# A change to a kernel

A Trainium2 kernel in raw Bass. Each change is traced through the code before it is run; then its result is given, and at the end why.

## The inputs

From the reference program:

~~~python
kernel_name = 'mk_adaln_d1_jaxref_r8_98bcf5'
~~~

The reference program's inputs, by name, type and shape:

~~~text
L0_attn_x: float32 [2, 1024, 128]
L0_attn_c_attn_w: float32 [384, 128]
L0_attn_c_attn_b: float32 [384]
L0_attn_q2l_w: float32 [32, 8]
L0_attn_q2l_b: float32 [32]
L0_attn_kv2l_w: float32 [32, 8]
L0_attn_kv2l_b: float32 [32]
L0_attn_l2o_w: float32 [8, 32]
L0_attn_l2o_b: float32 [8]
L0_attn_wqk_w: float32 [32, 32]
L0_attn_wqk_b: float32 [32]
L0_attn_cproj_w: float32 [128, 128]
L0_attn_cproj_b: float32 [128]
L0_ffn_w_router: float32 [128]
L0_ffn_W1: float32 [128, 512]
L0_ffn_b1: float32 [512]
L0_ffn_W2: float32 [512, 128]
L0_ffn_b2: float32 [128]
L0_c: float32 [2, 128]
L0_wmod: float32 [128, 768]
~~~

## The kernel

This version passes the check below. Parts that the changes do not touch are left out, as marked.

~~~python
from contextlib import ExitStack
import numpy as np
import concourse.bass as bass
from concourse import mybir
F32 = mybir.dt.float32
F32R = mybir.dt.float32r
BF16 = mybir.dt.bfloat16
ACT = mybir.ActivationFunctionType
ALU = mybir.AluOpType
AX = mybir.AxisListType
B, T, C = 2, 1024, 128
H, HD, L = 16, 8, 32
F = 512
KEEP = T // 2
G = 4
NG = H // G
NU = B * NG
# ... lines 18 to 24 stand in the diff
EPS = 1e-5
HALVES = [1, 0]
CHUNKS = [(ph, q, k, max(0, 128 * k - 512 * q), 512 - max(0, 128 * k - 512 * q))
          for ph, q in enumerate(HALVES) for k in range(4 * (q + 1))]
NC = len(CHUNKS)
# ... lines 30 to 33 left out
MAXES = [(ph, i, part, j, max(1, min(G, 512 // max_width(i, part))))
         for ph, q in enumerate(HALVES) for part in range(q, -1, -1) for i in range(4 * q, 4 * q + 4)
         for j in range(0, G, max(1, min(G, 512 // max_width(i, part))))]
NM = len(MAXES)
NM_END = [max(m for m in range(NM) if MAXES[m][0] == ph) + 1 for ph in range(2)]
RING = 3
LAG = 2
# ... lines 41 to 59 stand in the diff
AT = {i: n for n, i in enumerate(BLOCKS)}
FIRST_ROPES = [(0, 1), (1, 1), (1, 0), (0, 0)]
PREP = {(0, 0): ("proj", 0), (0, 1): ("proj", 1), (1, 0): ("proj", 2), (1, 1): ("proj", 3), (2, 0): ("wqk", 0),
        (2, 1): ("proj", 4), (3, 0): ("proj", 5), (4, 0): ("wqk", 1), (4, 1): ("proj", 6), (5, 0): ("proj", 7)}
JOBS = {(NC * (u - 2) + c, p): (*work, u) for u in range(2, NU) for (c, p), work in PREP.items()}
ROPE_STEP = {1: (0, 1), 2: (0, 0), 3: (1, 1), 5: (1, 0)}
# ... lines 66 to 72 stand in the diff
def plan():
    def act_cost(g):
        t, c = divmod(g, NC)
        return (G * CHUNKS[c][4] + STEP_COST + COPY_COST * (c in COPY_STEP) + HIGH_COST * (c in KH_STEP and t + 2 < NU) +
                JOB_COST * sum((g, p) in JOBS for p in range(2)) + sum(LATE_COST + SQRT_COST * (x == ("z", 0)) for x in LATE.get((t, c), ())))
    maxes, turns = {}, {}
    for v, (first, last) in MAX_AT.items():
# ... lines 80 to 83 left out
        for g in range(first, last + 1):
            while items and (g == last or at + cost[items[0]] / 2 < total * sum(act[:g - first + 1]) / sum(act)):
# ... lines 86 to 88 left out
                if m + 1 in NM_END:
                    turns.setdefault(g + 1, []).append(("turn", NM_END.index(m + 1), v))
    steps = []
# ... lines 92 to 98 stand in the diff
            order += mine[:share] + [x for x in rest if x]
            mine = mine[share:]
# ... lines 101 to 117 stand in the diff
        def sb(name, shape, dt=F32):
            return ctx.enter_context(nc.sbuf_tensor(name, shape, dt))
        def sem(name):
            return ctx.enter_context(nc.semaphore(name))
        xs = sb("xs", [128, B * NT, C])
        consts = sb("consts", [128, 272])
        ident = consts[:, 0:128]
        bvb = consts[:, 128:256]
        cols = consts[:, 256:272]
        weights = sb("weights", [128, 1024])
        wqk, cpT = weights[:, 0:128], weights[:, 128:256]
        tri = weights[:, 256:384]
# ... lines 130 to 133 left out
        identb = sb("identb", [128, 128], BF16)
        maskb = sb("maskb", [128, 128], BF16)
# ... lines 136 to 140 left out
        bc = sb("bc", [128, 6, B, C])
        modc = sb("modc", [128, 6, B])
        gate = sb("gate", [128, 10, B])
        yb = sb("yb", [128, 4])
# ... lines 145 to 165 left out
        scol = sb("scol", [128, B * NT])
        wsel = sb("wsel", [128, B * NT])
# ... lines 168 to 172 left out
        late, _ = sb("late", [128, 2 * G * T]), sb("late2", [128, 2 * G * T])
# ... lines 174 to 177 left out
        wqkvT, blockd = extra[:, 770:1154], extra[:, 1154:1282]
        diag = extra[:, 1282:2818].rearrange("p (r b c) -> p r b c", r=6, b=B)
        wraw = extra[0:SR, 2818:3330].rearrange("p (k m) -> p k m", k=4)
        m8 = extra[:, 3330:3458]
        first_w = extra[:, 3715:3907].rearrange("p (a m) -> p a m", a=2)
        l2oT, kvrep, kvb = extra[0:L, 3458:3586], extra[0:L, 3586:3714], extra[0:L, 3714:3715]
# ... lines 184 to 186 left out
        yT = extra[:, 0:1024].rearrange("p (s n) -> p s n", s=2)
        z2 = extra[:, 2050:4098].rearrange("p (t c) -> p t c", c=C)
        res = [extra[:, n:n + 512].rearrange("p (t c) -> p t c", c=C) for n in (1024, 4098)]
        h2T, srow = late[:, 0:2048], late[:, 2048:4096]
        eqm = late[:, 5120:6144]
        proc = late[:, 6144:8192].rearrange("p (t c) -> p t c", c=C)
        actT = parts[:].bitcast(F32).rearrange("p k n -> p (k n)").rearrange("p (s f n) -> p s f n", s=2, f=FT)
        before = [rope[:, n // 2, :].bitcast(BF16)[:, T * (n % 2):T * (n % 2) + T] for n in range(4)] + \
                 [tables[:].bitcast(BF16)[:, T * n:T * n + T] for n in range(4)]
# ... lines 196 to 201 stand in the diff
            return (first_ev, proj_count(0, n)) if u == 0 else (proj_ev, proj_count(u, n) - 8)
        def roped(u, a, half):
            if u == 0:
# ... lines 205 to 211 left out
        x_in = [sem(f"x_in{i}") for i in range(QD)]
        mod_in, qkv_in, attn_in, ffn_in, const_in = (sem(n) for n in (
            "mod_in", "qkv_in", "attn_in", "ffn_in", "const_in"))
        memsets = sem("memsets")
        first_ev, first_rope, pool_gates = (sem(n) for n in ("first_ev", "first_rope", "pool_gates"))
        silu_e, silu_done, mod_mm = (sem(n) for n in ("silu_e", "silu_done", "mod_mm"))
        gates_done, gao_done, diag_done, bc_mm, bc_done = (sem(n) for n in (
            "gates_done", "gao_done", "diag_done", "bc_mm", "bc_done"))
        m8_mm, m8_done, yb_mm, yb_done, wo_mm, wo_done = (sem(n) for n in (
            "m8_mm", "m8_done", "yb_mm", "yb_done", "wo_mm", "wo_done"))
        dve_step = sem("dve_step")
        stats, std_done, zn_done, zn_tr, hT_done = (sem(n) for n in (
            "stats", "std_done", "zn_done", "zn_tr", "hT_done"))
        qk_mm, qkH_done, qkL_done, v_mm, v_done = (sem(n) for n in (
            "qk_mm", "qkH_done", "qkL_done", "v_mm", "v_done"))
        wsplit_done, xadd_done, w2g_done = (sem(n) for n in ("wsplit_done", "xadd_done", "w2g_done"))
        q8_out, s8_in = [sem(f"q8_out{b}") for b in range(B)], sem("s8_in")
        proj_mm, proj_ev, rope_done, rope_step = (sem(n) for n in ("proj_mm", "proj_ev", "rope_done", "rope_step"))
        wqk_mm, qH_done, qL_done, kH_done, kL_done = (sem(n) for n in (
            "wqk_mm", "qH_done", "qL_done", "kH_done", "kL_done"))
        keys_in, queries_in = ([sem(f"{name}{h}") for h in range(2)] for name in ("keys_in", "queries_in"))
        q_staged, k_staged = ([sem(f"{name}{h}") for h in range(2)] for name in ("q_staged", "k_staged"))
        row_in, vu_done = [sem(f"row_in{h}") for h in range(2)], sem("vu_done")
        key_ones, first_s8 = sem("key_ones"), [sem(f"first_s8{h}") for h in range(2)]
        first_mm, first_high = sem("first_mm"), sem("first_high")
        max_mm, max_done, nm_step, nm_done, nm_tr, nmT_done = (sem(n) for n in (
            "max_mm", "max_done", "nm_step", "nm_done", "nm_tr", "nmT_done"))
        score_mm, exp_done, sel_done, pv_mm, o_done = (sem(n) for n in (
            "score_mm", "exp_done", "sel_done", "pv_mm", "o_done"))
        o_tr, ynat_done, yT_mm, yT_done, x1_mm, x1_done = (sem(n) for n in (
# ... lines 242 to 249 stand in the diff
        scratch = nc.dram_tensor("q8_scratch", [128, 4, B * T], F32, kind="Internal").ap()
        staged = nc.dram_tensor("operands", [2, 2, 2, SR, G * 512], F32, kind="Internal").ap()
        block = ctx.enter_context(nc.Block())
        CA, SA, CB, SBC, GA, GAO, GB, GBC, GBS, GB2 = range(10)
        ROWS = [GA, GAO, GB, GBC, GBS, GB2]
        BQ, BK, QB, QRB, KB, KRB, WB, LOB, CPB, B2 = range(10)
# ... lines 256 to 258 left out
        def _(sp):
# ... lines 260 to 276 left out
            def stage(u, a, half):
# ... lines 278 to 283 left out
                rows = staged[u % 2, a, half].rearrange("(s l) (j n) -> s (l j) n", s=3, j=G)
# ... lines 285 to 287 left out
            def load_keys(u, half):
                sp.wait_ge(k_staged[half], 32 * (u + 1))
                if u >= 2:
                    sp.wait_ge(score_mm, 2 * (NC * (u - 2) + LAST[HALVES.index(half)] + 1))
                sp.dma_start(stack[u % 2][0:SR, 1, half].bitcast(F32).rearrange("p j n -> p (j n)"),
                             staged[u % 2, 1, half]).then_inc(keys_in[half], 16)
            def load_first_queries(u, half):
                sp.wait_ge(q_staged[half], 32 * (u + 1))
                sp.dma_start(stack[u % 2][0:SR, 0, half].bitcast(F32).rearrange("p j n -> p (j n)"),
                             staged[u % 2, 0, half]).then_inc(queries_in[half], 16)
# ... lines 298 to 314 left out
            for u in range(1, NU):
                for half in HALVES:
# ... lines 317 to 327 stand in the diff
                sp.wait_ge(fin_done, 4 * (k + 1))
                sp.dma_start(od[:, 4 * i:4 * i + 4, :], proc[:, 4 * i:4 * i + 4, :]).then_inc(out_done, 16)
            sp.wait_ge(out_done, 16 * QD)
        @block.scalar
        def _(act):
            act.dma_start(extra[:, 0:770], d["mod"]).then_inc(mod_in, 16)
            act.dma_start(extra[:, 770:1282], d["qkv"]).then_inc(qkv_in, 16)
            act.dma_start(first_w.rearrange("p a m -> p (a m)"), d["first"]).then_inc(qkv_in, 16)
            act.dma_start(wraw, d["wlat"]).then_inc(attn_in, 16)
            act.dma_start(weights[:], d["weights"]).then_inc(attn_in, 16)
            act.dma_start(extra[0:L, 3458:3715], d["vmap"]).then_inc(attn_in, 16)
            act.wait_ge(mod_in, 16)
            nc.scalar.activation(sig[:, 0:B], cT, ACT.Exp, scale=-1.0).then_inc(silu_e, 1)
# ... lines 341 to 348 left out
            def first_rows(half, a):
                act.wait_ge(first_mm, 2 * (1 - half) + (a if half else 1 - a) + 1)
                nc.scalar.activation(s8[:, a, 512 * half:512 * half + 512], ps[0:SR, FIRST_BANK[half][a], :], ACT.Identity,
                                     bias=cols[0:SR, FIRST_BIAS + a:FIRST_BIAS + a + 1]).then_inc(first_high, 1)
# ... lines 353 to 373 left out
                nc.scalar.activation(rope_tile(u, a, half, rot), ps[:, BANK["proj", n, u], :], ACT.Identity,
                                     bias=bias).then_inc(proj_ev, 1)
# ... lines 376 to 382 left out
            def k_high(u, half):
                act.wait_ge(*roped(u, 1, half))
                if u >= 1:
                    act.wait_ge(k_staged[half], 32 * u)
                nc.scalar.copy(parts[:, 2, 512 * half:512 * half + 512],
                               rope_tile(u, 1, half, 0)).then_inc(kH_done, 1)
            def exps(t, c, pair):
                _, q, k, off, w = CHUNKS[c]
# ... lines 391 to 415 left out
            def o_copy(t, ph):
                q = HALVES[ph]
                act.wait_ge(pv_mm, NC * t + LAST[ph] + 1)
                if t >= 1:
                    act.wait_ge(o_tr, 2 * (t - 1) + ph + 1)
                nc.scalar.copy(oc[:, q], O).then_inc(o_done, 1)
            def gelu(k, f):
# ... lines 423 to 431 left out
            def late(kind, k):
# ... lines 433 to 439 left out
                if kind == "yT":
# ... lines 441 to 443 left out
                    nc.scalar.copy(yT[:, s, :], ps[:, LATE_BANK["yT"][k], :]).then_inc(yT_done, 1)
# ... lines 445 to 451 left out
                elif kind == "zT":
                    act.wait_ge(zT_mm, k + 1)
                    act.wait_ge(score_mm, 2 * NC * (NU - 1))
                    nc.scalar.activation(h2T[:, n5], ps[:, LATE_BANK["zT"][k], :], ACT.Identity,
                                         bias=gate[:, SBC, b:b + 1], scale=gate[:, CB, b:b + 1]).then_inc(h2T_done, 1)
                elif kind == "router":
# ... lines 458 to 471 stand in the diff
                nc.scalar.copy(bc[:].rearrange("p r b c -> p (r b c)")[:, 512 * n:512 * n + 512],
                               ps[:, BANK["rows", n, 0], :]).then_inc(bc_done, 1)
# ... lines 474 to 485 left out
            qk_high(1, 0)
            qk_high(1, 1)
# ... lines 488 to 512 stand in the diff
            for t in range(NU):
                for c in range(NC):
# ... lines 515 to 526 stand in the diff
                        elif kind == "wqk":
                            q_high(u, n)
                        elif kind == "turn":
# ... lines 530 to 540 left out
        def _(pool):
            nc.gpsimd.memset(stack[0][SR:SR + 2, 1].bitcast(F32), 1.0).then_inc(key_ones, 1)
            def rotate(u, a, half):
                for rot, table in ((0, cosT), (1, sinT)):
                    pool.wait_ge(*evicted(u, PROJ.index((a, half, rot))))
                    r = rope_tile(u, a, half, rot)
                    nc.gpsimd.tensor_tensor(r, r, table[:, 512 * half:512 * half + 512], ALU.mult).then_inc(rope_step, 1)
                pool.wait_ge(rope_step, 2 * roped(u, a, half)[1])
                plain, rotated = (rope_tile(u, a, half, rot) for rot in range(2))
                nc.gpsimd.tensor_tensor(plain, plain, rotated, ALU.add).then_inc(rope_done, 1)
# ... lines 551 to 576 left out
            def gates():
                steps = [0]
                def then(ins):
                    steps[0] += 1
                    ins.then_inc(pool_gates, 1)
                    pool.wait_ge(pool_gates, steps[0])
# ... lines 583 to 628 left out
        def _(dve):
            chain = [0]
            def then(ins):
                chain[0] += 1
                ins.then_inc(dve_step, 1)
                dve.wait_ge(dve_step, chain[0])
# ... lines 635 to 672 left out
            def qk_low(i, a):
                dve.wait_ge(qkH_done, 2 * AT[i] + a + 1)
                n = slice(512 * i, 512 * i + 512)
                nc.vector.scalar_tensor_tensor(out=q8[:, 2 * a + 1, n], in0=ps[:, QK_BANK[i][a], :],
                                               scalar=cols[:, BQ + a:BQ + a + 1], in1=q8[:, 2 * a, n].bitcast(F32),
                                               op0=ALU.add, op1=ALU.subtract).then_inc(qkL_done, 1)
            def v_copy(i):
                dve.wait_ge(v_mm, AT[i] + 1)
                nc.vector.tensor_tensor(vnat[:, 4 * i:4 * i + 4, :],
                                        ps[:, V_BANK[i], :].rearrange("p (t c) -> p t c", c=C),
                                        bvb.rearrange("p (o c) -> p o c", o=1).to_broadcast([128, 4, C]),
                                        ALU.add).then_inc(v_done, 1)
# ... lines 685 to 691 left out
            nc.vector.tensor_scalar(wqk, wqk, float(L) ** -0.5, None, ALU.mult).then_inc(wsplit_done, 1)
            nc.vector.tensor_scalar(bqk[:], cols[:, WB:WB + 1], float(L) ** -0.5, None,
                                    ALU.mult).then_inc(wsplit_done, 1)
            def first_low(half, a):
                dve.wait_ge(first_high, 2 * (1 - half) + (a if half else 1 - a) + 1)
                low = s8[32:64, a, 512 * half:512 * half + 512]
                nc.vector.scalar_tensor_tensor(out=low, in0=ps[32:64, FIRST_BANK[half][a], :],
                                               scalar=cols[32:64, FIRST_BIAS + a:FIRST_BIAS + a + 1],
                                               in1=low.bitcast(F32), op0=ALU.add,
# ... lines 701 to 713 stand in the diff
                dve.wait_ge(wo_mm, 1)
                dve.wait_ge(bc_done, 3)
                for b in range(B):
                    ins = nc.vector.tensor_tensor(woT[:, b, :], ps[:, BANK["wo", 0, 0], 0:128], bc[:, 0, b, :], ALU.mult)
                ins.then_inc(wo_done, 1)
            def q_low(u, ph):
# ... lines 720 to 722 left out
                nc.vector.scalar_tensor_tensor(out=parts[:, 1, n], in0=ps[:, BANK["wqk", ph, u], :],
                                               scalar=bqk[:, 0:1], in1=parts[:, 0, n].bitcast(F32),
                                               op0=ALU.add, op1=ALU.subtract).then_inc(qL_done, 1)
            def row_max(v, m):
                _, i, part, j, heads = MAXES[m]
# ... lines 728 to 732 left out
            def row_minima(v, ph):
                half, n = HALVES[ph], 2 * v + ph
                dve.wait_ge(max_done, NM * v + NM_END[ph])
# ... lines 736 to 744 left out
            def load_values(v):
                b, g = v // NG, v % NG
                if v >= 2:
                    dve.wait_ge(pv_mm, NC * (v - 1))
# ... lines 749 to 752 left out
            def norm(t, ph):
# ... lines 754 to 758 left out
                t0 = NT * b + 4 * q
                nc.vector.tensor_tensor(
                    ynat[:, t0:t0 + 4, G * HD * g:G * HD * (g + 1)].rearrange("p t (j e) -> p t j e", e=HD),
# ... lines 762 to 794 stand in the diff
            def late(kind, k):
                s = k % 2
                if kind == "compare":
                    compare(k)
                elif kind == "rank":
                    n = slice(NT * k, NT * k + NT)
                    dve.wait_ge(sig_done, k + 1)
# ... lines 802 to 808 stand in the diff
                    i = ORDER[k]
                    dve.wait_ge(x1_mm, k + 1)
# ... lines 811 to 813 left out
                    dve.wait_ge(xadd_done, B)
                    nc.vector.tensor_tensor(xs[:, 4 * i:4 * i + 4, :],
                                            ps[:, LATE_BANK["x1"][k], :].rearrange("p (t c) -> p t c", c=C),
                                            xs[:, 4 * i:4 * i + 4, :], ALU.add).then_inc(x1_done, 1)
                    dve.wait_ge(x1_done, k + 1)
                    norm_stats(i, stats2)
# ... lines 820 to 826 stand in the diff
                                            ps[:, LATE_BANK["f2"][k], :].rearrange("p (t c) -> p t c", c=C),
                                            bc[:, 5, i // 2:i // 2 + 1, :].to_broadcast([128, 4, C]),
# ... lines 829 to 841 stand in the diff
            def rotate_first(a, half):
                for rot, table in ((0, cosT), (1, sinT)):
                    i = PROJ.index((a, half, rot))
                    dve.wait_ge(proj_mm, proj_count(0, i))
                    nc.vector.scalar_tensor_tensor(out=rope_tile(0, a, half, rot), in0=ps[:, BANK["proj", i, 0], :],
                                                   scalar=cols[:, QB + 2 * a + rot:QB + 2 * a + rot + 1],
                                                   in1=table[:, 512 * half:512 * half + 512], op0=ALU.add,
                                                   op1=ALU.mult).then_inc(first_ev, 1)
                dve.wait_ge(first_ev, 2 * FIRST_ROPES.index((a, half)) + 2)
                nc.vector.tensor_tensor(rope_tile(0, a, half, 0), rope_tile(0, a, half, 0), rope_tile(0, a, half, 1),
                                        ALU.add).then_inc(first_rope, 1)
            def k_low_first(half):
                dve.wait_ge(kH_done, HALVES.index(half) + 1)
# ... lines 855 to 863 left out
            dve.wait_ge(x_in[2], 16)
            norm_stats(2, stats)
# ... lines 866 to 875 stand in the diff
            normalise_first(2)
            parts_out(0)
            rotate_first(1, 0)
            rotate_first(0, 0)
            k_low_first(0)
            normalise_first(3)
# ... lines 882 to 891 stand in the diff
                    row_max(u, n)
                    if n + 1 in NM_END:
                        row_minima(u, NM_END.index(n + 1))
# ... lines 895 to 919 left out
        def _(pe):
            mm = nc.tensor.matmul
# ... lines 922 to 944 left out
            def first_rows(half, a):
                pe.wait_ge(hT_done, AT[half] + 1)
# ... lines 947 to 962 stand in the diff
            def bank_free(kind, n, u, bank=None):
                bank = BANK[kind, n, u] if bank is None else bank
                content_read(bank)
                last[bank] = (kind, n, u)
                return ps[:, bank, :]
            def content_read(bank):
                if bank in last:
# ... lines 970 to 979 left out
                        pe.wait_ge(v_done, AT[m] + 1)
                    elif before_kind == "mod":
# ... lines 982 to 987 stand in the diff
                        pe.wait_ge(bc_done, m + 1)
                    elif before_kind == "wo":
# ... lines 990 to 1003 left out
                    elif before_kind == "router":
                        pe.wait_ge(srow_done, m + 1)
                    elif before_kind == "compare":
                        pe.wait_ge(scol_done, m + 1)
                    elif before_kind == "rank":
                        pe.wait_ge(wsel_done, m + 1)
                    elif before_kind == "f1":
                        pe.wait_ge(gelu_done, m + 1)
# ... lines 1012 to 1023 left out
                mm(bank_free("wqk", ph, u), wqk, rope_tile(u, 0, half, 0),
                   start=True, stop=True).then_inc(wqk_mm, 1)
# ... lines 1026 to 1043 left out
            def turn(v, ph):
# ... lines 1045 to 1049 left out
            def scores(t, c, pair):
                _, q, k, off, w = CHUNKS[c]
# ... lines 1052 to 1059 left out
            def values(t, c):
# ... lines 1061 to 1063 left out
                else:
                    pe.wait_ge(exp_done, 2 * NC * t + 2 * c + 2)
# ... lines 1066 to 1071 left out
            def norm(t, ph):
# ... lines 1073 to 1078 left out
            def first_layer(n):
                k, f = n // FT, n % FT
                i = ORDER[k]
                mm(bank_free("f1", n, 0, bank=F1_BANK[k][f]), w1[:, 128 * f:128 * f + 128],
                   h2T[:, 512 * i:512 * i + 512], start=True, stop=True).then_inc(f1_mm, 1)
            def late(kind, k):
                if kind == "f1":
                    first_layer(k)
                    return
                if kind in ("gelu", "sqrt"):
                    return
# ... lines 1090 to 1096 stand in the diff
                if kind == "yT":
                    pe.wait_ge(ynat_done, 2 * (NG * b + NG - 1) + HALVES.index(i % 2) + 1)
                    for n in range(4):
# ... lines 1100 to 1117 left out
                elif kind == "router":
                    pe.wait_ge(h2T_done, k + 1)
# ... lines 1120 to 1128 stand in the diff
                    bank = ps[:, LATE_BANK["x1"][k], :]
                    for n in range(4):
                        ins = mm(bank[:, 128 * n:128 * n + 128], h2T[:, 512 * i + 128 * n:512 * i + 128 * n + 128],
                                 gate_diag[b], start=False, stop=True, skip_group_check=True)
                    ins.then_inc(res_mm, 1)
                elif kind == "f2":
# ... lines 1135 to 1146 stand in the diff
                                     start=(j == 0), stop=(j == NT - 1))
                    ins.then_inc(rank_mm, 1)
            pe.wait_ge(const_in, 16)
            modulation()
            transposes(1)
            pe.wait_ge(qkv_in, 32)
# ... lines 1153 to 1158 stand in the diff
            project(0, 4)
            project(0, 5)
# ... lines 1161 to 1177 stand in the diff
                elif kind == "turn":
                    turn(u, n)
                elif kind == "wqk":
                    map_q(u, n)
                elif kind == "rows":
                    rows(n)
                elif kind == "wo":
# ... lines 1185 to 1191 stand in the diff
                    pe.wait_ge(key_ones, t + 1)
                for c in range(NC):
                    if c in (0, LAST[0] + 1):
                        pe.wait_ge(row_in[HALVES[CHUNKS[c][0]]], 16 * (t + 1))
# ... lines 1196 to 1223 left out
def lay_out(i):
    f = {k: np.asarray(v) for k, v in i.items()}
    cols = np.zeros((128, 16), np.float32)
# ... lines 1227 to 1234 left out
    cols[:, 7] = np.tile(f["L0_attn_l2o_b"], H)
# ... lines 1236 to 1238 left out
    for a in range(2):
        cols[0:SR, 14 + a] = np.tile(bcn[C * a:C * a + L], 3)
    wlat = np.zeros((3, G, HD, 4, L, G), np.float32)
    wqk = np.zeros((L, G, L, G), np.float32)
# ... lines 1243 to 1253 left out
    tri = (at[None, :] > at[:, None]).astype(np.float32)
    blockd = (at[None, :] // HD == at[:, None] // HD).astype(np.float32)
    return {
# ... lines 1257 to 1261 left out
        "first": np.concatenate([np.tile(wc[C * a:C * a + L].T, (1, 3)) for a in range(2)], 1),
# ... lines 1263 to 1282 left out
~~~

## The check

Each version is built for the chip and then run in the instruction-level simulator with its race detector on. The run must end, and the outputs must be finite and agree with the reference within bounds. A version can fail by a data race, a semaphore race, a deadlock, NaN or inf, wrong values, a read of memory that it has not written, or a refusal by the build. The simulator fills memory that was never written with NaN and refuses most reads of bytes that still belong to an earlier tile.

## Change 1, to the kernel above

~~~diff
--- before.py
+++ after.py
@@ -18,7 +18,6 @@
 NT = T // 128
 QD = B * T // 512
 FT = F // 128
-COMPARES = 3 * NT - 2
 SR = 3 * L
 NEG = -3.0e38
 MASKED = -1.0e30
@@ -41,19 +40,21 @@
 ORDER = [0, 1, 3, 2]
 LATE = {(NU - 2, 0): [("yT", 0)], (NU - 2, 1): [("x1", 0)], (NU - 2, 2): [("yT", 1)], (NU - 2, 3): [("x1", 1)],
         (NU - 2, 6): [("z", 0)], (NU - 2, 8): [("z", 1)],
-        (NU - 1, 0): [("zT", 0)], (NU - 1, 1): [("zT", 1), ("router", 0)], (NU - 1, 2): [("router", 1)],
-        (NU - 1, 3): [("compare", 0)],
-        (NU - 1, 4): [(kind, n) for n in range(2 * FT) for kind in ("f1", "gelu")],
-        (NU - 1, 6): [("f2", 0)], (NU - 1, 8): [("f2", 1)], (NU - 1, 9): [("weights", 0), ("rank", 0)],
-        (NU - 1, 10): [("fin", 0), ("fin", 1)]}
-TAIL = [("values", NC - 2), ("yT", 2), ("values", NC - 1), ("norm", 1), ("sqrt", 0), ("x1", 2), ("yT", 3),
-        ("z", 2), ("x1", 3), ("zT", 2), ("z", 3), ("router", 2), ("f1", 8), ("zT", 3), ("f1", 9), ("gelu", 8),
-        ("router", 3), ("f1", 10), ("compare", 1), ("gelu", 9), ("f1", 11), ("gelu", 10), ("res", 2), ("res", 3),
-        ("f1", 12), ("gelu", 11), ("f1", 13), ("gelu", 12), ("f1", 14), ("gelu", 13), ("f1", 15), ("gelu", 14),
-        ("f2", 2), ("gelu", 15), ("weights", 1), ("rank", 1), ("fin", 2), ("f2", 3), ("fin", 3)]
-LATE_BANK = {"yT": (4, 4, 4, 5), "x1": (5, 5, 0, 1), "zT": (7, 7, 4, 5), "router": (4, 4, 7, 4),
-             "compare": (7,) * 2, "rank": (5,) * 2, "f2": (5, 7, 4, 7)}
-F1_BANK = ((4, 5, 7, 4), (5, 7, 4, 5), (2, 3, 6, 5), (2, 3, 6, 5))
+        (NU - 1, 0): [("zT", 0)], (NU - 1, 2): [("zT", 1), ("router", 0)], (NU - 1, 3): [("router", 1)],
+        (NU - 1, 4): [("compare", 0)] + [(kind, n) for n in range(2 * FT) for kind in ("f1", "gelu")] + [("f2", 0)],
+        (NU - 1, 6): [("f2", 1)], (NU - 1, 7): [("weights", 0), ("rank", 0)], (NU - 1, 8): [("fin", 0), ("fin", 1)],
+        (NU - 1, 11): [("yT", 2)]}
+TAIL = [("values", NC - 2), ("x1", 2), ("values", NC - 1), ("sqrt", 0), ("norm", 1), ("z", 2), ("yT", 3), ("x1", 3),
+        ("zT", 2), ("router", 2), ("z", 3), ("f1", 8), ("compare", 1), ("f1", 9), ("f1", 10), ("zT", 3), ("f1", 11),
+        ("router", 3), ("compare", 2), ("gelu", 8), ("res", 2), ("f1", 12), ("gelu", 9), ("f1", 13), ("gelu", 10),
+        ("f1", 14), ("gelu", 11), ("f1", 15), ("res", 3), ("f2", 2), ("gelu", 12), ("gelu", 13), ("gelu", 14),
+        ("gelu", 15), ("weights", 1), ("rank", 1), ("fin", 2), ("f2", 3), ("fin", 3)]
+COMPARE = [(0, range(NT), (0, T)), (1, range(NT // 2, NT), (T // 2, T)), (1, range(NT // 2), (0, T))]
+COMPARED = [sum(n <= m for n in (0, 1, 1)) for m in range(B)]
+LATE_BANK = {"yT": (4, 4, 4, 4), "x1": (5, 5, 5, 1), "zT": (7, 7, 0, 3), "router": (4, 4, 2, 0),
+             "compare": (7, 2, 2), "rank": (4, 4), "f2": (4, 7, 2, 0)}
+LAST_BANK = 7
+F1_BANK = ((4, 5, 7, 4), (5, 7, 4, 5), (6, 7, 4, 3), (6, 7, 4, 3))
 PROJ = [(a, half, rot) for a in range(2) for half in HALVES for rot in range(2)]
 FIRST_PROJ = [0, 1, 4, 5, 6, 7, 2, 3]
 BLOCKS = [1, 0, 2, 3]
@@ -66,7 +67,7 @@
 KH_STEP = {5: 1, 7: 0}
 KL_STEP = {6: 1, 8: 0}
 NM_PRE = NM_END[0] + 4
-MAX_AT = {0: (0, 2), 1: (3, NC - 1), **{v: (NC * (v - 1) + 1, NC * v - 1) for v in range(2, NU)}}
+MAX_AT = {0: (0, 2), 1: (2, NC - 1), **{v: (NC * (v - 1) + 1, NC * v - 1) for v in range(2, NU)}}
 STEP_COST, COPY_COST, HIGH_COST, JOB_COST, LATE_COST, MAX_COST = 400, 600, 600, 650, 800, 90
 SQRT_COST = 2600
 COPY_STEP = [(LAST[ph] + LAG + 1) % NC for ph in range(2)]
@@ -92,7 +93,7 @@
     for g in range(NC * NU):
         t, c = divmod(g, NC)
         mine, order = list(maxes.get(g, ())), []
-        norm = [("norm", 1, t - 1)] if c == 3 and t else [("norm", 0, t)] if c == NC - 1 else []
+        norm = [("norm", 1, t - 1)] if c == 3 and t else [("norm", 0, t)] if c == NC - 1 - (t == NU - 1) else []
         for left, rest in ((4, [("scores", 0, t)]), (3, [JOBS.get((g, 0))] + [("scores", 1, t)]),
                            (2, turns.get(g, []) + [("values", 0, t)]), (1, [JOBS.get((g, 1))] + norm)):
             share = -(-len(mine) // left)
@@ -101,17 +102,20 @@
         steps.append(order)
     return steps
 STEPS = plan()
-BEHIND = {4: [("rows", 0, 0)], 6: [("proj", 0, 1), ("proj", 1, 1)], 8: [("rows", 1, 0), ("proj", 2, 1)],
-          9: [("proj", 3, 1)], 10: [("rows", 2, 0)], 12: [("wo", 0, 0)], 16: [("wqk", 0, 1)], 17: [("proj", 4, 1)],
-          18: [("proj", 5, 1)], 22: [("wqk", 1, 1)], 23: [("proj", 6, 1)], 24: [("proj", 7, 1)],
-          NM_END[0] - 1: [("turn", 0, 0)]}
+BEHIND = {3: [("proj", 0, 1), ("proj", 1, 1)], 4: [("proj", 2, 1), ("proj", 3, 1)], 6: [("rows", 1, 0)], 8: [("rows", 2, 0)],
+          10: [("wo", 0, 0)], 13: [("wqk", 0, 1)], 14: [("proj", 4, 1)], 15: [("proj", 5, 1)],
+          19: [("wqk", 1, 1)], 20: [("proj", 6, 1)], 21: [("proj", 7, 1)], NM_END[0] - 1: [("turn", 0, 0)]}
 PRE = [x for m in range(NM_PRE) for x in [("max", m, 0)] + BEHIND.get(m, [])]
 BANKS = (4, 5, 7)
+PRE_BANKS = (5, 6, 0, 2, 7, 1, 3, 4)
 BANK = {("proj", 0, 0): 5, ("proj", 1, 0): 7, ("proj", 4, 0): 4, ("proj", 5, 0): 0, ("wqk", 0, 0): 2, ("proj", 6, 0): 3,
         ("proj", 7, 0): 5, ("proj", 2, 0): 7, ("proj", 3, 0): 1, ("wqk", 1, 0): 3}
 FIRST_BANK = {1: (2, 3), 0: (5, 3)}
-BANK.update({x: BANKS[n % 3] for n, x in enumerate(PRE + [y for order in STEPS for y in order
-                                                         if y[0] not in ("scores", "values")] + [("norm", 1, NU - 1)])})
+TURN = PRE.index(("turn", 0, 0))
+BANK.update({x: PRE_BANKS[n % 8] for n, x in enumerate(PRE[:TURN])})
+BANK.update({x: BANKS[n % 3] for n, x in enumerate(PRE[TURN:] + [y for order in STEPS for y in order if y[0] not in (
+    "scores", "values")] + [("norm", 1, NU - 1)])})
+BANK["rows", 0, 0] = 4
 T_BANK, QK_BANK, V_BANK = (1, 0, 4, 5), ((0, 2), (7, 1), (0, 2), (7, 1)), (6, 4, 6, 4)
 def adaln_block(nc, d, out):
     with ExitStack() as ctx:
@@ -196,6 +200,8 @@
         ps = ctx.enter_context(nc.psum_tensor("ps", [128, 8, 512], F32))
         E = [ps[:, 0:2, :], ps[:, 2:4, :]]
         O = ps[:, 6, :]
+        GT_COUNT = [sum(1 + (128 * j > COMPARE[m][2][0]) + (128 * (j + 1) < COMPARE[m][2][1])
+                        for m in range(n + 1) for j in COMPARE[m][1]) + (NT // 2 if n == 2 else 0) for n in range(3)]
         def proj_count(u, n):
             return 8 * u + (FIRST_PROJ.index(n) if u == 0 else n) + 1
         def evicted(u, n):
@@ -242,8 +248,8 @@
             "o_tr", "ynat_done", "yT_mm", "yT_done", "x1_mm", "x1_done"))
         stats2, std2, z2_done, zT_mm, h2T_done, sc_mm, srow_done = (sem(n) for n in (
             "stats2", "std2", "z2_done", "zT_mm", "h2T_done", "sc_mm", "srow_done"))
-        f1_mm, gelu_done, f2_mm, proc_done, res_step, res_done, res_mm = (sem(n) for n in (
-            "f1_mm", "gelu_done", "f2_mm", "proc_done", "res_step", "res_done", "res_mm"))
+        f1_mm, gelu_done, f2_half, f2_mm, proc_done, res_step, res_done, res_mm = (sem(n) for n in (
+            "f1_mm", "gelu_done", "f2_half", "f2_mm", "proc_done", "res_step", "res_done", "res_mm"))
         scol_mm = sem("scol_mm")
         scol_done, gt_done, rank_mm, sig_done, wsel_done, fin_done, out_done = (sem(n) for n in (
             "scol_done", "gt_done", "rank_mm", "sig_done", "wsel_done", "fin_done", "out_done"))
@@ -317,11 +323,12 @@
                     stage(u, 0, half)
                 if u + 1 < NU:
                     load_s8(u + 1)
+                if u == 1:
+                    for half in HALVES:
+                        load_first_queries(u, half)
                 for half in HALVES:
                     stage(u, 1, half)
                 for half in HALVES:
-                    if u == 1:
-                        load_first_queries(u, half)
                     load_keys(u, half)
             od = out.rearrange("b (t p) c -> p (b t) c", p=128)
             for k, i in enumerate(ORDER):
@@ -458,14 +465,14 @@
                     act.wait_ge(sc_mm, k + 1)
                     nc.scalar.copy(srow[:, n5], ps[:, LATE_BANK["router"][k], :]).then_inc(srow_done, 1)
                 elif kind == "weights":
-                    act.wait_ge(scol_done, k + 1)
+                    act.wait_ge(scol_done, COMPARED[k])
                     nc.scalar.activation(sig[:, NT * k:NT * k + NT], scol[:, NT * k:NT * k + NT], ACT.Exp,
                                          scale=-1.0).then_inc(sig_done, 1)
-            def diagonals():
+            def diagonals(first):
                 act.wait_ge(gao_done, 1)
-                for n, which in enumerate(ROWS):
+                for n in range(first, first + 3):
                     for b in range(B):
-                        ins = nc.scalar.activation(diag[:, n, b, :], ident, ACT.Copy, scale=gate[:, which, b:b + 1])
+                        ins = nc.scalar.activation(diag[:, n, b, :], ident, ACT.Copy, scale=gate[:, ROWS[n], b:b + 1])
                 ins.then_inc(diag_done, 1)
             def rows_out(n):
                 act.wait_ge(bc_mm, n + 1)
@@ -488,25 +495,27 @@
             deviation(3)
             qk_high(0, 0)
             qk_high(0, 1)
+            diagonals(0)
             modulated(2)
+            diagonals(3)
             k_high(0, 0)
             qk_high(2, 0)
             qk_high(2, 1)
+            rows_out(0)
             q_high(0, 1)
             modulated(3)
             qk_high(3, 0)
             qk_high(3, 1)
-            diagonals()
             nc.scalar.activation(yb[:, 2:3], epsc[:], ACT.Exp)
             for kind, n, u in PRE:
                 if kind == "turn":
                     turned(u, n)
                 elif kind == "proj":
                     projected(u, n)
+                    if n == 7:
+                        k_high(1, 1)
                 elif kind == "wqk":
                     q_high(u, n)
-                    if n == 1:
-                        k_high(1, 1)
                 elif kind == "rows":
                     rows_out(n)
             k_high(1, 0)
@@ -515,12 +524,17 @@
                     g = NC * t + c
                     for kind, n, u in STEPS[g]:
                         if kind == "scores":
+                            if t == NU - 1 and n == 0:
+                                if c == COPY_STEP[0]:
+                                    o_copy(t, 0)
+                                if c == COPY_STEP[1]:
+                                    o_copy(t - 1, 1)
                             exps(t, c, n)
                             if n == 1 and c in LAST and t + 2 < NU:
                                 load_queries(t + 2, LAST.index(c))
-                            if n == 0 and c == COPY_STEP[0]:
+                            if n == 0 and c == COPY_STEP[0] and t < NU - 1:
                                 o_copy(t, 0)
-                            if n == 0 and c == COPY_STEP[1] and t >= 1:
+                            if n == 0 and c == COPY_STEP[1] and 1 <= t < NU - 1:
                                 o_copy(t - 1, 1)
                         elif kind == "proj":
                             projected(u, n)
@@ -701,13 +715,13 @@
                                                op1=ALU.subtract).then_inc(first_s8[half], 1)
             def output_map():
                 dve.wait_ge(m8_mm, 1)
-                nc.vector.tensor_tensor(m8, ps[:, 2, 0:128], blockd, ALU.mult).then_inc(m8_done, 1)
                 dve.wait_ge(yb_mm, 1)
-                nc.vector.tensor_tensor(yb[:, 0:1], ps[:, 3, 0:1], cols[:, LOB:LOB + 1], ALU.add).then_inc(yb_done, 1)
+                nc.vector.tensor_tensor(m8, ps[:, 6, 0:128], blockd, ALU.mult).then_inc(m8_done, 1)
+                nc.vector.tensor_tensor(yb[:, 0:1], ps[:, 6, 128:129], cols[:, LOB:LOB + 1], ALU.add).then_inc(yb_done, 1)
             def output_constant():
                 dve.wait_ge(yb_mm, 2)
                 dve.wait_ge(pool_gates, 17)
-                then(nc.vector.tensor_tensor(yb[:, 1:2], ps[:, 3, 1:2], cols[:, CPB:CPB + 1], ALU.add))
+                then(nc.vector.tensor_tensor(yb[:, 1:2], ps[:, 6, 129:130], cols[:, CPB:CPB + 1], ALU.add))
                 nc.vector.tensor_scalar(gate[:, GAO, :], gate[:, GA, :], yb[:, 1:2], None,
                                         ALU.mult).then_inc(gao_done, 1)
             def output_map_gated():
@@ -762,33 +776,38 @@
                     o[:, :, 0:HD].rearrange("p (t j) e -> p t j e", j=G),
                     rec.rearrange("p (t j) o -> p t j o", j=G).to_broadcast([128, 4, G, HD]),
                     ALU.mult).then_inc(ynat_done, 1)
-            def compare(b):
+            def compare(m):
+                b, tiles, (lo, hi) = COMPARE[m]
                 S = srow[:, T * b:T * b + T]
-                dve.wait_ge(scol_mm, b + 1)
-                nc.vector.tensor_copy(scol[:, NT * b:NT * b + NT],
-                                      ps[:, LATE_BANK["compare"][b], 0:NT]).then_inc(scol_done, 1)
-                if b:
+                n = slice(NT * b + tiles[0], NT * b + tiles[-1] + 1)
+                dve.wait_ge(scol_mm, m + 1)
+                nc.vector.tensor_copy(scol[:, n], ps[:, LATE_BANK["compare"][m], 0:len(tiles)]).then_inc(scol_done, 1)
+                if m:
                     dve.wait_ge(rank_mm, b)
                 else:
                     for done in (qH_done, qL_done, kH_done, kL_done, rope_done):
                         dve.wait_ge(done, 4 * (NU - 1) if done is rope_done else 2 * NU)
-                dve.wait_ge(scol_done, b + 1)
-                if b:
-                    dve.wait_ge(gt_done, COMPARES * b)
-                for j in range(NT):
+                dve.wait_ge(scol_done, m + 1)
+                if m:
+                    dve.wait_ge(gt_done, GT_COUNT[m - 1])
+                if m == 2:
+                    for j in range(NT // 2, NT):
+                        nc.vector.tensor_scalar(before[j][:, 0:lo + T // 2], S[:, 0:lo + T // 2],
+                                                scol[:, NT * b + j:NT * b + j + 1], None, ALU.is_lt).then_inc(gt_done, 1)
+                for j in tiles:
                     blk = slice(128 * j, 128 * (j + 1))
                     ins = nc.vector.scalar_tensor_tensor(out=eqm[:, blk], in0=S[:, blk],
                                                          scalar=scol[:, NT * b + j:NT * b + j + 1],
                                                          in1=tri, op0=ALU.is_equal, op1=ALU.mult)
                 then(ins)
-                for j in range(NT):
+                for j in tiles:
                     sj = scol[:, NT * b + j:NT * b + j + 1]
                     gj, blk = before[j], slice(128 * j, 128 * (j + 1))
-                    if j:
-                        nc.vector.tensor_scalar(gj[:, 0:128 * j], S[:, 0:128 * j], sj, None,
+                    if 128 * j > lo:
+                        nc.vector.tensor_scalar(gj[:, lo:128 * j], S[:, lo:128 * j], sj, None,
                                                 ALU.is_lt).then_inc(gt_done, 1)
-                    if j < NT - 1:
-                        nc.vector.tensor_scalar(gj[:, 128 * (j + 1):], S[:, 128 * (j + 1):], sj, None,
+                    if 128 * (j + 1) < hi:
+                        nc.vector.tensor_scalar(gj[:, 128 * (j + 1):hi], S[:, 128 * (j + 1):hi], sj, None,
                                                 ALU.is_le).then_inc(gt_done, 1)
                     nc.vector.scalar_tensor_tensor(out=gj[:, blk], in0=S[:, blk], scalar=sj, in1=eqm[:, blk],
                                                    op0=ALU.is_lt, op1=ALU.add).then_inc(gt_done, 1)
@@ -802,7 +821,7 @@
                     then(nc.vector.tensor_scalar(sig[:, n], sig[:, n], 1.0, None, ALU.add))
                     then(nc.vector.reciprocal(sig[:, n], sig[:, n]))
                     dve.wait_ge(rank_mm, k + 1)
-                    nc.vector.scalar_tensor_tensor(out=wsel[:, n], in0=ps[:, LATE_BANK["rank"][0], 0:NT],
+                    nc.vector.scalar_tensor_tensor(out=wsel[:, n], in0=ps[:, LATE_BANK["rank"][k], 0:NT],
                                                    scalar=float(KEEP), in1=sig[:, n], op0=ALU.is_lt,
                                                    op1=ALU.mult).then_inc(wsel_done, 1)
                 elif kind == "x1":
@@ -820,7 +839,7 @@
                 elif kind == "z":
                     dve.wait_ge(std2, k + 1)
                     normalise(ORDER[k], z2, in_bank(k) if k >= 2 else xs).then_inc(z2_done, 1)
-                elif kind == "f2":
+                elif kind == "f2" and k < QD - 1:
                     i = ORDER[k]
                     dve.wait_ge(f2_mm, k + 1)
                     nc.vector.tensor_tensor(proc[:, 4 * i:4 * i + 4, :],
@@ -829,13 +848,22 @@
                                             ALU.add).then_inc(proc_done, 1)
                 elif kind == "fin":
                     dve.wait_ge(wsel_done, k // 2 + 1)
-                    dve.wait_ge(proc_done, k + 1)
+                    if k < QD - 1:
+                        dve.wait_ge(proc_done, k + 1)
                     if k >= 2:
                         dve.wait_ge(res_mm, k - 1)
                     else:
                         dve.wait_ge(res_done, k + 1)
                     for n in range(4):
                         t = 4 * ORDER[k] + n
+                        if k == QD - 1 and n % 2 == 0:
+                            dve.wait_ge(*((f2_mm, QD) if n else (f2_half, QD)))
+                            nc.vector.tensor_tensor(proc[:, t:t + 2, :],
+                                                    ps[:, LAST_BANK if n else LATE_BANK["f2"][k], 128 * n:128 * n + 256].rearrange(
+                                                        "p (t c) -> p t c", c=C),
+                                                    bc[:, 5, B - 1:B, :].to_broadcast([128, 2, C]),
+                                                    ALU.add).then_inc(proc_done, 1)
+                            dve.wait_ge(proc_done, k + 1 + n // 2)
                         nc.vector.scalar_tensor_tensor(out=proc[:, t, :], in0=proc[:, t, :], scalar=wsel[:, t:t + 1],
                                                        in1=(in_bank(k) if k >= 2 else res[k])[:, n, :], op0=ALU.mult,
                                                        op1=ALU.add).then_inc(fin_done, 1)
@@ -866,10 +894,14 @@
             first_low(1, 1)
             rotate_first(0, 1)
             rotate_first(1, 1)
+            output_map()
+            nc.vector.tensor_copy(identb[:], ident).then_inc(memsets, 1)
+            nc.vector.tensor_scalar(maskb[:], tri, MASKED, None, ALU.mult).then_inc(memsets, 1)
             q_low(0, 0)
             k_low_first(1)
             first_low(0, 1)
             first_low(0, 0)
+            output_constant()
             dve.wait_ge(x_in[3], 16)
             norm_stats(3, stats)
             parts_out(1)
@@ -882,10 +914,6 @@
             q_low(0, 1)
             parts_out(2)
             parts_out(3)
-            nc.vector.tensor_copy(identb[:], ident).then_inc(memsets, 1)
-            nc.vector.tensor_scalar(maskb[:], tri, MASKED, None, ALU.mult).then_inc(memsets, 1)
-            output_map()
-            output_constant()
             load_values(0)
             for kind, n, u in PRE:
                 if kind == "max":
@@ -947,16 +975,17 @@
                 mm(bank_free("first", half, a, bank=FIRST_BANK[half][a])[0:SR, :], first_w[:, a, :],
                    hT[:, 512 * half:512 * half + 512], start=True, stop=True).then_inc(first_mm, 1)
             def value_map():
-                mm(bank_free("m8", 0, 0, bank=2)[:, 0:128], l2oT, kvrep, start=True, stop=True).then_inc(m8_mm, 1)
-                bank = bank_free("yb", 0, 0, bank=3)
-                mm(bank[:, 0:1], l2oT, kvb, start=True, stop=True).then_inc(yb_mm, 1)
+                bank = bank_free("m8", 0, 0, bank=6)
+                mm(bank[:, 0:128], l2oT, kvrep, start=True, stop=True).then_inc(m8_mm, 1)
+                mm(bank[:, 128:129], l2oT, kvb, start=True, stop=True).then_inc(yb_mm, 1)
+            def value_constant():
                 pe.wait_ge(yb_done, 1)
-                mm(bank[:, 1:2], cpT, yb[:, 0:1], start=True, stop=True).then_inc(yb_mm, 1)
+                mm(bank_free("yb", 0, 0, bank=6)[:, 129:130], cpT, yb[:, 0:1], start=True, stop=True).then_inc(yb_mm, 1)
             def output_map():
                 pe.wait_ge(m8_done, 1)
                 mm(bank_free("wo", 0, 0)[:, 0:128], m8, cpT, start=True, stop=True).then_inc(wo_mm, 1)
             def rows(n):
-                pe.wait_ge(diag_done, 1)
+                pe.wait_ge(diag_done, 2)
                 mm(bank_free("rows", n, 0), ones[:], diag.rearrange("p r b c -> p (r b c)")[:, 512 * n:512 * n + 512],
                    start=True, stop=True).then_inc(bc_mm, 1)
             last = {}
@@ -982,6 +1011,7 @@
                         pe.wait_ge(gates_done, 4)
                     elif before_kind == "m8":
                         pe.wait_ge(m8_done, 1)
+                        pe.wait_ge(yb_done, 1)
                     elif before_kind == "yb":
                         pe.wait_ge(gao_done, 1)
                     elif before_kind == "rows":
@@ -1090,7 +1120,6 @@
                 i = ORDER[k]
                 b, s, n5 = i // 2, k % 2, slice(512 * i, 512 * i + 512)
                 if kind == "x1" and k >= 2:
-                    pe.wait_ge(exp_done, 2 * NC * NU)
                     pe.wait_ge(xadd_done, B)
                 if kind in LATE_BANK:
                     bank = bank_free(kind, k, 0, bank=LATE_BANK[kind][k])
@@ -1120,9 +1149,10 @@
                     pe.wait_ge(ffn_in, 32)
                     mm(bank, wrb, h2T[:, n5], start=True, stop=True).then_inc(sc_mm, 1)
                 elif kind == "compare":
-                    pe.wait_ge(srow_done, 2 * (k + 1))
-                    for n in range(NT):
-                        ins = nc.tensor.transpose(bank[:, n:n + 1], srow[0:1, T * k + 128 * n:T * k + 128 * n + 128],
+                    cb, tiles, _ = COMPARE[k]
+                    pe.wait_ge(srow_done, 2 + k)
+                    for n, j in enumerate(tiles):
+                        ins = nc.tensor.transpose(bank[:, n:n + 1], srow[0:1, T * cb + 128 * j:T * cb + 128 * j + 128],
                                                   ident[0:1, 0:1])
                     ins.then_inc(scol_mm, 1)
                 elif kind == "res":
@@ -1135,12 +1165,16 @@
                     pe.wait_ge(gelu_done, FT * (k + 1))
                     pe.wait_ge(w2g_done, B)
                     for n in range(4):
+                        if k == QD - 1 and n == 2:
+                            bank = bank_free("f2", k, 1, bank=LAST_BANK)
                         for f in range(FT):
                             ins = mm(bank[:, 128 * n:128 * n + 128], actT[:, s, f, 128 * n:128 * n + 128],
                                      w2g[:, b, f, :], start=(f == 0), stop=(f == FT - 1))
+                        if n == 1:
+                            ins.then_inc(f2_half, 1)
                     ins.then_inc(f2_mm, 1)
                 elif kind == "rank":
-                    pe.wait_ge(gt_done, COMPARES * (k + 1))
+                    pe.wait_ge(gt_done, GT_COUNT[COMPARED[k] - 1])
                     for n in range(NT):
                         for j in range(NT):
                             ins = mm(bank[:, n:n + 1], before[j][:, 128 * n:128 * n + 128], onesb[:, 0:1],
@@ -1153,6 +1187,7 @@
             first_rows(1, 0)
             first_rows(1, 1)
             pe.wait_ge(wsplit_done, 4)
+            value_map()
             project(0, 0)
             project(0, 1)
             transposes(0)
@@ -1161,17 +1196,18 @@
             map_q(0, 0)
             first_rows(0, 1)
             first_rows(0, 0)
+            value_constant()
             project_block(1)
             project_block(0)
             for n in FIRST_PROJ[4:]:
                 project(0, n)
             transposes(2)
             project_block(2)
+            pe.wait_ge(memsets, 9)
+            rows(0)
             map_q(0, 1)
             transposes(3)
             project_block(3)
-            value_map()
-            pe.wait_ge(memsets, 9)
             for kind, n, u in PRE:
                 if kind == "max":
                     max_scores(u, n)
@@ -1185,7 +1221,7 @@
                     output_map()
                 else:
                     project(u, n)
-            for bank in (0, 1, 2, 3):
+            for bank in (0, 1, 2, 3, 6):
                 content_read(bank)
             for t in range(NU):
                 if t < 2:
~~~

### Trace

1. Hunks in order.
 - `COMPARES` is removed.
 - `LATE`, `TAIL`, `COMPARE`, `COMPARED`, `LATE_BANK`, `LAST_BANK` and `F1_BANK` are rescheduled or new.
 - `MAX_AT[1]` starts at 2.
 - The last `norm(0)` is at c=10.
 - `BEHIND` changes, and PRE now uses eight banks. `("rows",0,0)` is on bank 4.
 - New: `GT_COUNT`, `f2_half`.
 - SP: `load_first_queries` moves up.
 - ACT: weights wait, split `diagonals`, early `rows_out(0)`, `k_high(1,1)`, and `o_copy` before exps for t=7.
 - DVE: `output_map` on bank 6, `compare` in three parts, rank bank, f2/fin split; `output_map`, `identb`/`maskb` and `output_constant` move earlier.
 - PE: value map split, `diag_done` 2, an exp wait removed, compare, f2 and rank changed; `content_read(6)` is added.

2. Bank 6, early. `value_map` writes columns 0:128 and 128:129. DVE waits `m8_mm` 1 and `yb_mm` 1 before either read, so no read meets a PE write. `value_constant` passes `bank_free("yb"...)` with last = m8, which waits `m8_done` and `yb_done`. `project_block(0)` (V_BANK[0]=6) then waits `gao_done`. Each matmul's start clears only written-bits, and none accumulates. The inputs l2oT and cpT arrive under `attn_in`; PE has just waited `wsplit_done` 4, whose DVE producer reads `weights`. The `attn_in` wait itself is left out.

3. Does this close a cycle? PE `project_block(0)` needs `gao_done`. DVE reaches `output_constant` after `q_low(0,0)`, `k_low_first(1)` and `first_low(0,*)`. These need PE `map_q(0,0)` and `first_rows(0,*)`, issued before `value_constant`. ACT runs `qk_high(1,*)`, then `deviation(3)`, which presumably needs the stats of block 3 that DVE issues after `first_low(0,0)`. ACT's `first_rows(0,*)` is therefore not behind `qk_high(0,*)`. `yb_mm` 2 needs `m8_done` and `yb_done`, which come from `output_map` ahead of it. `pool_gates` 17 comes from Pool lines left out.

4. Diagonals and rows(0). `diagonals(0)` and `diagonals(3)` increment once each, and `rows` waits 2. Row indices 0–2 and 3–5 cover ROWS. Bank 4 last held transposes(2), whose reader `modulated(2)` precedes `diagonals(3)` on ACT. `project_block(3)` reuses bank 4 (V_BANK[3]) after `bc_done` 1, and ACT issues `rows_out(0)` before `qk_high(3,*)`. `memsets` 9 is reachable, since its last DVE increments moved earlier. Other waits on that semaphore are left out.

5. PRE. The entries still cover proj 0–7, wqk 0–1, rows 1–2 and wo, once each. Every use goes through `bank_free`; before the loop banks 0–3 and now 6 are drained. `k_high(1,1)` sits after proj 7, hence after proj 4 and 5. The order "half 1, then half 0" of `kH_done` is kept. SP loads the queries after both `stage(1,0,*)` calls, with the same `q_staged` wait.

6. `MAX_AT[1]=(2,11)`. At g=2 the v=0 maxes are appended before the v=1 ones. Can PE stall at g=2 on keys of u=1? `k_high(1,0)` is issued before the main loop. The low part is in left-out lines; nothing printed puts it inside the steps.

7. Does `("norm",1,7)` land on bank 5, where x1 2 now stays for fin 2? If widths are 128..512 on the diagonal part and 512 off it (the helper is left out), ph 0 has 11+16=27 maxes, ph 1 has 11, NM=38. The list holds 5 (turn and four maxes) + 273 maxes + 15 turns + 60 jobs + 15 norms = 368 entries before it. 368 mod 3 = 2 gives bank 7. `norm(0,7)` has index 367, bank 5, and x1 2 waits for it through `bank_free`. No later F1, rank or f2 bank is 5 or 1, so the residual survives.

8. Last turn. `o_copy(7,0)` at c=10 waits `pv_mm` 92, reached by values(7) at c=9. `norm(0,7)` follows on PE at c=10, making `ynat_done` 15. `yT 2` at c=11 needs 2·7+0+1=15, which matches. `o_copy(6,1)` at c=2 waits `pv_mm` 84, from step (7,1).

9. The removed `exp_done` wait. x1 2 uses bank 5, not a score bank. The first tail writes to banks 0–3 (x1 3 on 1, zT 2 on 0) come after values(11), whose printed branch waits 168+22+2=192, all exps; the other branch is left out. f1 8 on bank 6 follows norm 1, whose transposes read `oc`, filled by the final `o_copy`.

10. Tail banks.
 - router 2 on bank 2; compare 1 waits `srow_done` 3; compare 2 waits `scol_done` 2 and `srow_done` 4; f2 2 waits `scol_done` 3.
 - zT 3 on 3, then f1 11 after h2T_done 4, then f1 15 after gelu_done 12.
 - router 2 and router 3 stand before f1 8 and f1 12, so their `h2T_done` waits cover the unwaited h2T reads.
 - rank 1 on bank 4 follows f1 14, and gelu 14 precedes weights 1 on ACT.

11. Compare. GT_COUNT: m=0 gives 2+18+2=22. m=1 (tiles 4–7, 512:1024) gives 2+3+3+2=10, total 32. m=2 gives 2+3+3+3=11 plus 4, total 47. The increments match: m=2 issues four extra `is_lt` over columns 0:512 for j=4..7. ORDER[2]=3 is the second half of batch 1, so m=1 needs only `srow_done` 3. Together m=1 and m=2 fill all 1024 columns of all eight tiles: lower columns `is_lt`, upper `is_le`. Overwriting `before` waits `rank_mm` 1. COMPARED=[1,3], so rank waits 22 and 47, and weights waits 1 and 3.

12. f2 3. `f2_half` increments once per k, reaching 4=QD. Columns 0:256 lie in bank 0 (router 3 read, `srow_done` 4), and 256:512 in bank 7 (f1 13, covered by `gelu_done` 16). DVE reads bank 0 while PE writes bank 7, so no collision arises. `proc_done`: three, then 4 and 5, against waits k+1+n//2 = 4 and 5. Each DVE instruction has one PSUM tensor input. DVE skips f2 3, but fin 3 raises `proc_done` itself, so nothing waits on a missing increment.

13. Weighing. No printed line shows a fault. The riskiest new access is x1 2 living in bank 5 beside rotating banks, closed by the count giving norm 1 bank 7. Next is the dropped exp wait, closed by values(11). The residue is in left-out lines (Pool gates, `memsets` waits, `k_low` placement). The forecast is a pass.

Verdict before the run: it passes the check (chance of passing: 77 in 100).

### Result

The version passed the check. It also gave the right result on a Trainium2 chip.

## Why change 1 passed

A near version failed with a data race:

~~~text
PsumBankConflict: PSUM bank conflict (core 0): DVE READ(ps) and the earlier PE WRITE(ps) both use PSUM bank 0, partitions 0-31, and nothing orders them: the earlier instruction is PE instruction #1837 and engine DVE is only synchronized with PE instructions through #1829.
Prior Instruction I-6594 :  PE Matmult out=[dt.float32@ps_set+384:[[4096, 128], [1, 128]]] in=[dt.float32@w2g_set+896:[[1024, 128], [1, 128]], dt.float32@parts_set+3968:[[4096, 128], [1, 128]]] start_tensor_calc=False stop_tensor_calc=True tile_size=(128, 128) tile_position=(0, 0)  update:S[f2_mm]++1
[cut]
~~~

From that version to this one:

~~~diff
--- before.py
+++ after.py
@@ -54,4 +54,5 @@
 LATE_BANK = {"yT": (4, 4, 4, 4), "x1": (5, 5, 5, 1), "zT": (7, 7, 0, 3), "router": (4, 4, 2, 0),
              "compare": (7, 2, 2), "rank": (4, 4), "f2": (4, 7, 2, 0)}
+LAST_BANK = 7
 F1_BANK = ((4, 5, 7, 4), (5, 7, 4, 5), (6, 7, 4, 3), (6, 7, 4, 3))
 PROJ = [(a, half, rot) for a in range(2) for half in HALVES for rot in range(2)]
@@ -715,6 +716,6 @@
             def output_map():
                 dve.wait_ge(m8_mm, 1)
+                dve.wait_ge(yb_mm, 1)
                 nc.vector.tensor_tensor(m8, ps[:, 6, 0:128], blockd, ALU.mult).then_inc(m8_done, 1)
-                dve.wait_ge(yb_mm, 1)
                 nc.vector.tensor_tensor(yb[:, 0:1], ps[:, 6, 128:129], cols[:, LOB:LOB + 1], ALU.add).then_inc(yb_done, 1)
             def output_constant():
@@ -859,5 +860,5 @@
                             dve.wait_ge(*((f2_mm, QD) if n else (f2_half, QD)))
                             nc.vector.tensor_tensor(proc[:, t:t + 2, :],
-                                                    ps[:, LATE_BANK["f2"][k], 128 * n:128 * n + 256].rearrange(
+                                                    ps[:, LAST_BANK if n else LATE_BANK["f2"][k], 128 * n:128 * n + 256].rearrange(
                                                         "p (t c) -> p t c", c=C),
                                                     bc[:, 5, B - 1:B, :].to_broadcast([128, 2, C]),
@@ -1165,4 +1166,6 @@
                     pe.wait_ge(w2g_done, B)
                     for n in range(4):
+                        if k == QD - 1 and n == 2:
+                            bank = bank_free("f2", k, 1, bank=LAST_BANK)
                         for f in range(FT):
                             ins = mm(bank[:, 128 * n:128 * n + 128], actT[:, s, f, 128 * n:128 * n + 128],
~~~

The easiest place to break is the last `f2`, whose first half DVE reads while PE still computes the second. DVE starts on `(f2_half, QD)`, which PE raises at `n == 1`. The eight matmuls for `n` = 2 and 3 are not ordered with that read. The passing version sends them to another bank: `bank = bank_free("f2", k, 1, bank=LAST_BANK)`, bank 7, while the first half stays in bank 0.

The near version kept all four column blocks in bank 0. Its message names PE instruction #1837, which writes `ps_set+384` (`n` = 3) with `f2_mm` attached. DVE was synchronized only through #1829, eight matmuls earlier: the `n` = 1 matmul carrying `f2_half`. The DVE reader's own line is cut; it is likely the `proc` add for `n` = 0. Disjoint columns do not help. The Trainium skill's PSUM page states the rule: engines must be kept apart by bank and quadrant, not by address.

The same rule governs `output_map`. `dve.wait_ge(yb_mm, 1)` now stands before the `m8` read; the `proj_mm` waits in `rotate_first` ahead of it already cover PE's column 128 matmul.

The trace in hindsight. The forecast was right. Step 12 decided it ("DVE reads bank 0 while PE writes bank 7").

The numbers recount: `GT_COUNT` 22, 32, 47; `proc_done` 4 and 5; `exp_done` 192; entry 368 giving bank 7.

Step 13 ranked `x1` 2 in bank 5 as riskiest; the near run shows that the split `f2` was the place that had broken.

Step 3 guessed at `deviation(3)`; steps 5 and 10 rely on partly unprinted `content_read` waits, step 6 on the unprinted `k_low`, step 7 on an unprinted `max_width`, and step 9 on one `values` branch. The pass settles these doubts for the simulator's check, and the chip gave the right result.

To carry over. When a change lets one engine read part of a PSUM result before the rest is computed, check that the remaining writes go to another bank (or quadrant) or are waited for. Disjoint columns of one bank are not enough.
